# A change to a kernel

A Trainium2 kernel in raw Bass. Each change is traced through the code before it is run; then its result is given, and at the end why.

## The inputs

The reference program's inputs, by name, type and shape:

~~~text
x: float32 [128, 128, 128]
adj: float32 [128, 128, 128]
nodemask: float32 [128, 128]
L0_gnn_W1: float32 [5, 128, 256]
L0_gnn_b1: float32 [5, 256]
L0_gnn_W2: float32 [5, 256, 128]
L0_gnn_b2: float32 [5, 128]
L0_gnn_fusion_w: float32 [5]
L0_ffn_Wg: float32 [8, 128]
L0_ffn_bg: float32 [8]
L0_ffn_W1: float32 [8, 512, 128]
L0_ffn_b1: float32 [8, 512]
L0_ffn_W2: float32 [8, 128, 512]
L0_ffn_b2: float32 [8, 128]
L1_gnn_W: float32 [128, 128]
L1_gnn_b: float32 [128]
L1_ffn_sW1: float32 [128, 128]
L1_ffn_sb1: float32 [128]
L1_ffn_sW2: float32 [128, 128]
L1_ffn_sb2: float32 [128]
L1_ffn_sW3: float32 [128, 128]
L1_ffn_sb3: float32 [128]
L1_ffn_eW1: float32 [4, 128, 128]
L1_ffn_eb1: float32 [4, 128]
L1_ffn_eW2: float32 [4, 128, 64]
L1_ffn_eb2: float32 [4, 64]
L1_ffn_eW3: float32 [4, 64, 128]
L1_ffn_eb3: float32 [4, 128]
L1_ffn_gW: float32 [128, 4]
L1_ffn_gb: float32 [4]
~~~

## The kernel

This version passes the check below. Parts that the changes do not touch are left out, as marked.

~~~python
import numpy as np
import concourse.bass as bass
from concourse import mybir
from contextlib import ExitStack
F32 = mybir.dt.float32
F16 = mybir.dt.float16
F32R = mybir.dt.float32r
I32 = mybir.dt.int32
ALU = mybir.AluOpType
ACT = mybir.ActivationFunctionType
AX = mybir.AxisListType
P = 128
B = 128
N = P
D = P
R = 4
W = R * P
# ... lines 18 to 28 left out
HC = H0 // P
# ... lines 30 to 36 left out
E1 = 4
# ... lines 38 to 40 left out
def consts():
# ... lines 42 to 47 left out
    before = (i[:, None] < i[None, :]).astype(np.float32)
# ... lines 49 to 53 left out
        np.broadcast_to(np.arange(P, dtype=np.float32), (P, P)),
# ... lines 55 to 59 left out
        np.broadcast_to(np.arange(P, dtype=np.float32), (P, P)),
        np.broadcast_to(np.arange(NCOL, dtype=np.float32), (P, NCOL)),
    ], axis=1).astype(np.float16)
    selp = np.zeros((2 * R * E1, R, 2, P), np.float32)
    for k in range(R):
        for e in range(E1):
            selp[k * E1 + e::R * E1, k, e // 2, (e % 2) * 64:(e % 2) * 64 + 64] = 1
# ... lines 67 to 71 left out
def build(nc, x_tok, x_grp, a_grp, w_grp, fus, wg, bg, w_exp, a_t, w_gcn, b_gcn, mask_t,
          w_s, b_s, e_w1, e_w2, e_w3, b_e, b_out, gw, gb, cf_d, ch_d, sel_d, selp_d, out):
    xln_d = nc.dram_tensor("xln_scratch", (B * N, D), F32, kind="Internal").ap()
    y_d = nc.dram_tensor("expert_rows_scratch", (NTP * TILE, D), F32, kind="Internal").ap()
    c_d = [nc.dram_tensor(f"group_rows_scratch{g}", (GB[g] * R * GPT[g] * GN[g], D), F32, kind="Internal").ap()
           for g in range(len(GROUPS))]
    top = ExitStack()
    with top:
        def alloc(ctx, name, shape, dt=F32):
            return ctx.enter_context(nc.sbuf_tensor(name, shape, dt))
        def bank(ctx, name, shape, dt=F32):
            return ctx.enter_context(nc.psum_tensor(name, shape, dt))
        def sem(name):
            return top.enter_context(nc.semaphore(name))
# ... lines 86 to 122 left out
        with ExitStack() as ctx:
# ... lines 124 to 143 left out
            yt = alloc(ctx, "yt", [P, W])
            ht = alloc(ctx, "ht", [P, 2, W])
# ... lines 146 to 151 left out
            p_t = bank(ctx, "p_t", [P, R, D])
            p_h = [bank(ctx, f"p_h{c}", [P, W]) for c in range(2)]
# ... lines 154 to 176 left out
            h_done = sem("g_h_done")
# ... lines 178 to 185 left out
            with nc.Block() as block:
                @block.sync
                def _(sp):
# ... lines 189 to 194 left out
                    def store(j):
                        g, b = batch_of[j]
                        rows = GPT[g] * GN[g]
                        dst = c_d[g][b * R * rows:(b + 1) * R * rows, :].rearrange("(k r) d -> r k d", r=rows)
                        sp.wait_ge(orl_ready, j + 1)
                        sp.dma_start(dst, orl[j % 2][0:rows, :, :]).then_inc(stored[j % 2], 16)
# ... lines 201 to 242 left out
                def _(act):
# ... lines 244 to 247 left out
                    def body(i, p, first, middle, back):
                        j = i + p
                        q = 1 - p
                        if middle:
                            act.wait_ge(t_done, j)
                            nc.scalar.activation(yt[:, :], p_t[:, :, :].rearrange("p r d -> p (r d)"), ACT.Copy)\
                              .then_inc(yt_ready, 1)
                            for c in range(2):
                                act.wait_ge(h_done, 2 * j + c - 1)
                                nc.scalar.activation(ht[:, c, :], p_h[c][:, :], ACT.Relu,
# ... lines 258 to 265 left out
                def _(pe):
                    def body(i, p, first, middle, back):
# ... lines 268 to 289 left out
                        if middle:
                            pe.wait_ge(ys_ready, j)
                            for k in range(R):
                                last = nc.tensor.transpose(p_t[:, k, :], ys[:, k, :], ident)
# ... lines 294 to 302 left out
                        if middle:
                            pe.wait_ge(w_loaded[q], 8 * i + 16 if p else 8 * i)
                            pe.wait_ge(yt_ready, j)
                            for c in range(2):
                                nc.tensor.matmul(p_h[c][:, :], wj[q][:, c * P:(c + 1) * P], yt[:, :],
                                                 start=True, stop=True).then_inc(h_done, 1)
# ... lines 309 to 312 left out
                def _(dve):
# ... lines 314 to 317 left out
                    nc.vector.tensor_scalar(fe[:, :], fw[:, :], fm[:, 0:1], None, ALU.subtract).then_inc(fus_s, 1)
# ... lines 319 to 331 left out
                    def body(i, p, first, middle, back):
# ... lines 333 to 374 left out
                        if first:
# ... lines 376 to 383 left out
                            for k in range(R):
                                last = nc.vector.tensor_scalar(xs[p][:, k, :], xg[p][:, k, :], mv[p][:, k, 0:1],
                                                               dsc[p][:, k:k + 1], ALU.subtract, ALU.mult)
# ... lines 387 to 400 left out
        with ExitStack() as ctx:
# ... lines 402 to 413 left out
            xt = alloc(ctx, "gxt", [P, 2, W])
            p_sel = [bank(ctx, f"p_sel{p}", [P, RG, D]) for p in range(2)]
            p_t = [bank(ctx, f"p_gt{h}", [P, R, D]) for h in range(2)]
# ... lines 417 to 432 left out
            with nc.Block() as block:
# ... lines 434 to 471 left out
                def _(act):
                    def body(i, p, first, second, third, last_):
                        j = i + p
                        if third:
# ... lines 476 to 485 left out
                            for h in range(2):
                                act.wait_ge(t_done, 2 * j - 3 + h)
                                nc.scalar.activation(xt[:, h, :], p_t[h][:, :, :].rearrange("p r d -> p (r d)"),
                                                     ACT.Copy).then_inc(xt_ready, 1)
                    turns4(act, NB, body)
                @block.tensor
                def _(pe):
                    def body(i, p, first, second, third, last_):
# ... lines 494 to 512 left out
                        if third:
                            for h in range(2):
                                pe.wait_ge(xl_ready, 2 * j - 3 + h)
                                for k in range(R):
                                    last = nc.tensor.transpose(p_t[h][:, k, :], xl[p][:, h * R + k, :], ident)
# ... lines 518 to 558 left out
        with ExitStack() as ctx:
# ... lines 560 to 610 left out
            with nc.Block() as block:
# ... lines 612 to 619 left out
                def _(act):
                    iota = ch[:, CH_I:CH_I + P].unsqueeze(2).to_broadcast([P, P, TB])
                    nc.scalar.activation(iota_l[:, :, :], iota, ACT.Copy).then_inc(iota_set, 1)
                    iota = ch[:, CH_H:CH_H + NCOL].unsqueeze(2).to_broadcast([P, NCOL, TB])
                    nc.scalar.activation(iota_c[:, :, :], iota, ACT.Copy).then_inc(iota_set, 1)
                    act.wait_ge(dif_ready, 1)
                    nc.scalar.activation(dif[:, :], dif[:, :], ACT.Exp).then_inc(exp_done, 1)
                    def times_node(m, p):
                        act.wait_ge(hot_s, m + 1)
                        for k in range(2):
                            last = nc.scalar.activation(lp[p][k][:, :, :], hot[k][:, :, :], ACT.Copy,
# ... lines 631 to 672 left out
                def _(dve):
# ... lines 674 to 679 left out
                    flat = lambda t: t[:, :, :].rearrange("p b e -> p (b e)")
                    src = lg
                    for k in range(2):
# ... lines 683 to 690 left out
                        if k == 0:
                            step(nc.vector.scalar_tensor_tensor(flat(lg), flat(mask[0]), BIG, flat(lg),
# ... lines 693 to 695 left out
                    nc.vector.tensor_tensor(dif[:, :], top_s[1][:, :], top_s[0][:, :], ALU.subtract)\
# ... lines 697 to 773 left out
        ws = alloc(top, "ws", [P, 3 * P])
        bs = alloc(top, "bs", [P, 2])
        w1 = alloc(top, "w1", [P, E1, P])
        w2 = alloc(top, "w2", [P, E1, P // 2])
        w3 = alloc(top, "w3", [P, 2, D])
        be = alloc(top, "be", [P, E1 + 2])
        vraw = alloc(top, "vraw", [KV, R, D])
        gws = alloc(top, "gws", [P, E1])
        gbs = alloc(top, "gbs", [P, E1])
        selraw = alloc(top, "selraw", [2 * R * E1, R, 2, P])
        c_loaded = sem("l_consts_loaded")
        NC = 13
        with ExitStack() as ctx:
# ... lines 787 to 790 left out
            xh = [alloc(ctx, f"exh{p}", [P, W], F32R) for p in range(2)]
            xl = [alloc(ctx, f"exl{p}", [P, W], F32R) for p in range(2)]
            hr = [alloc(ctx, f"ehr{k}", [P, W]) for k in range(2)]
            hh = alloc(ctx, "ehh", [P, HC, W], F32R)
            hl = alloc(ctx, "ehl", [P, HC, W], F32R)
            yt = [alloc(ctx, f"eyt{p}", [P, W]) for p in range(2)]
# ... lines 797 to 799 left out
            p_h = [bank(ctx, f"p_eh{c}", [P, W]) for c in range(HC)]
            p_y = [bank(ctx, f"p_ey{p}", [P, W]) for p in range(2)]
# ... lines 802 to 811 left out
            h_done = sem("e_h_done")
# ... lines 813 to 821 left out
            with nc.Block() as block:
                @block.sync
                def _(sp):
                    for dst, src in ((wgcn[:, :], w_gcn), (bgcn[:, :], b_gcn), (maskt[:, :], mask_t),
                                     (ws[:, :], w_s), (bs[:, :], b_s), (w1[:, :, :], e_w1), (w2[:, :, :], e_w2),
                                     (w3[:, :, :], e_w3), (be[:, :], b_e), (vraw[:, :, :], b_out),
                                     (gws[:, :], gw), (gbs[:, :], gb), (selraw[:, :, :, :], selp_d)):
                        sp.dma_start(dst, src).then_inc(c_loaded, 16)
                    dst = y_d.rearrange("(t p) d -> p t d", p=P)
                    with sp.Fori(0, NTP - 1, 2) as i:
                        for p in range(2):
                            sp.wait_ge(yo_ready, i + p + 1)
                            sp.dma_start(dst[:, bass.ds((i + p) * R, R), :], yo[p][:, :, :]).then_inc(stored[p], 16)
# ... lines 835 to 855 left out
                def _(act):
                    def evacuate(j, p):
                        act.wait_ge(x_done, j + 1)
                        nc.scalar.activation(xh[p][:, :], p_x[:, :, :].rearrange("p r d -> p (r d)"), ACT.Copy)\
                          .then_inc(xh_ready, 1)
                    def hidden(j, p, c):
                        act.wait_ge(h_done, HC * j + c + 1)
                        act.wait_ge(hl_ready, HC * j + c + 1)
                        nc.scalar.activation(hr[c % 2][:, :], p_h[c][:, :], ACT.Relu, bias=bc[p][:, c:c + 1])\
                          .then_inc(hr_ready, 1)
                        act.wait_ge(hr_ready, HC * j + c + 1)
                        nc.scalar.activation(hh[:, c, :], hr[c % 2][:, :], ACT.Copy).then_inc(hh_ready, 1)
                    def turned(j, i, p):
                        act.wait_ge(yo_done, j + 1)
                        act.wait_ge(stored[p], 8 * i + 1)
                        nc.scalar.activation(yo[p][:, :, :], p_yo[:, :, :], ACT.Copy).then_inc(yo_ready, 1)
# ... lines 872 to 891 left out
                def _(pe):
# ... lines 893 to 897 left out
                    def parts(dst, w_hi, w_lo, a_hi, a_lo, start, stop):
                        nc.tensor.matmul(dst, w_hi, a_hi, start=start, stop=False)
                        nc.tensor.matmul(dst, w_hi, a_lo, start=False, stop=False)
                        return nc.tensor.matmul(dst, w_lo, a_hi, start=False, stop=stop)
                    def up(j, p, c):
                        parts(p_h[c][:, :], wh[p][:, cols1(c)], wl[p][:, cols1(c)], xh[p][:, :], xl[p][:, :],
                              True, True).then_inc(h_done, 1)
# ... lines 905 to 917 left out
                    def turn(i, p, after, before):
# ... lines 919 to 922 left out
                        up(j, p, 0)
                        if before:
                            down(j - 1, q, 2)
                        up(j, p, 1)
# ... lines 927 to 936 left out
                        up(j, p, 2)
# ... lines 938 to 941 left out
                        up(j, p, 3)
# ... lines 943 to 949 left out
                    turn(NTP - 2, 0, True, True)
                    turn(NTP - 2, 1, False, True)
                    down(NTP - 1, 1, 2)
                    down(NTP - 1, 1, 3)
                    transpose_y(NTP - 1, 1)
                @block.vector
                def _(dve):
                    dve.sem_inc(stored[0], 1)
                    dve.sem_inc(stored[1], 1)
                    dve.sem_inc(hl_ready, 2)
                    def take(j, p, w, half, ready):
                        cols = slice(half * H0, (half + 1) * H0)
                        nc.vector.tensor_copy(wh[p][:, cols], w[:, cols]).then_inc(wh_ready, 1)
                        dve.wait_ge(wh_ready, 2 * j + half + 1)
                        nc.vector.tensor_tensor(wl[p][:, cols], w[:, cols], wh[p][:, cols].bitcast(F32),
                                                ALU.subtract).then_inc(ready, 1)
                    def of_tile(j):
                        e = dve.value_load(texp[0:1, bass.ds(j, 1)], min_val=0, max_val=E0 - 1)
                        return wall[:, bass.ds(e, 1), :].rearrange("p a w -> p (a w)")
                    def take_1(j, p, w):
                        nc.vector.tensor_copy(bc[p][:, :], w[:, WW:EW])
                        take(j, p, w, 0, w1_ready)
                    def x_lo(j, p):
                        dve.wait_ge(xh_ready, j + 1)
                        nc.vector.tensor_tensor(xl[p][:, :], p_x[:, :, :].rearrange("p r d -> p (r d)"),
                                                xh[p][:, :].bitcast(F32), ALU.subtract).then_inc(xl_ready, 1)
                    def h_lo(j, c):
                        dve.wait_ge(hh_ready, HC * j + c + 1)
                        nc.vector.tensor_tensor(hl[:, c, :], hr[c % 2][:, :], hh[:, c, :].bitcast(F32), ALU.subtract)\
                          .then_inc(hl_ready, 1)
                    def rows(j, p):
                        dve.wait_ge(y_done, j + 1)
                        nc.vector.tensor_scalar(yt[p][:, :], p_y[p][:, :], bc[p][:, HC:HC + 1], None,
                                                ALU.add).then_inc(yt_ready, 1)
                    def turn(i, p, after, before):
                        j = i + p
                        q = 1 - p
                        if after and before:
                            w = of_tile(j + 1)
                        h_lo(j, 0)
                        if before:
                            rows(j - 1, q)
                        if after and before:
                            dve.wait_ge(yt_ready, j)
                            take_1(j + 1, q, w)
                        h_lo(j, 1)
                        if after:
                            x_lo(j + 1, q)
                        h_lo(j, 2)
                        if after and before:
                            take(j + 1, q, w, 1, w2_ready)
                        h_lo(j, 3)
                    for t in range(2):
                        w = of_tile(t)
                        take_1(t, t, w)
                        take(t, t, w, 1, w2_ready)
                    x_lo(0, 0)
                    turn(0, 0, True, False)
                    turn(0, 1, True, True)
                    with dve.Fori(2, NTP - 3, 2) as i:
                        turn(i, 0, True, True)
                        turn(i, 1, True, True)
                    turn(NTP - 2, 0, True, True)
                    turn(NTP - 2, 1, False, True)
                    rows(NTP - 1, 1)
        with ExitStack() as ctx:
            NB = B // R
            vout = alloc(ctx, "vout", [KV, R, D], F32R)
            selp = alloc(ctx, "selp", [2 * R * E1, R, 2, P], F32R)
            ones = alloc(ctx, "ones_l", [P, 1])
            at = [alloc(ctx, f"at{p}", [P, R, P]) for p in range(2)]
            yg = [alloc(ctx, f"yg{p}", [P, 2, R, D]) for p in range(2)]
            idx = [alloc(ctx, f"idx{p}", [P, 2, R], I32) for p in range(2)]
            st = [alloc(ctx, f"st_l{k}", [P, R, 6]) for k in range(2)]
            mv = [alloc(ctx, f"mv_l{k}", [P, R, 2]) for k in range(2)]
            pre = [alloc(ctx, f"pre_l{k}", [P, 2 * R]) for k in range(2)]
            root = [alloc(ctx, f"root_l{k}", [P, 2 * R]) for k in range(2)]
            rd = alloc(ctx, "rd", [P, R])
            nb = [alloc(ctx, f"nb{k}", [P, R]) for k in range(2)]
            dm = alloc(ctx, "dm", [P, R])
# ... lines 1030 to 1035 stand in the diff
            he = [alloc(ctx, f"he{e}", [P, W]) for e in range(E1)]
            rp = [alloc(ctx, f"rp{k}", [P, W]) for k in range(2)]
            rc = [alloc(ctx, f"rc{k}", [P, W]) for k in range(2)]
            cw = alloc(ctx, "cw", [P, R, E1])
            cws = alloc(ctx, "cws", [P, P // (R * E1), R, E1], F32R)
            cwt = alloc(ctx, "cwt", [KV, P], F32R)
            outx = [alloc(ctx, f"outx{p}", [P, R, D]) for p in range(2)]
            sm = [alloc(ctx, f"sm{k}", [P, R, E1]) for k in range(6)]
            sv = [alloc(ctx, f"sv{k}", [P, R]) for k in range(8)]
            p_h = [bank(ctx, f"p_lh{k}", [P, W]) for k in range(2)]
            p_t = bank(ctx, "p_lt", [P, R, D])
            p_hl = bank(ctx, "p_hl", [P, R, D])
            p_ag = bank(ctx, "p_ag", [P, R, D])
            p_sm = bank(ctx, "p_sm", [P, 512])
            p_cb = bank(ctx, "p_cb", [P, R, D])
            p_out = bank(ctx, "p_out", [P, R, D])
            LG, CT = 16, P
            flat = lambda t: t[:, :, :].rearrange("p r d -> p (r d)")
            set_ = sem("l_set")
            v_s = sem("l_v_s")
            cw_s = sem("l_cw_s")
            a_loaded = pair("l_a_loaded")
            gathered = pair("l_gathered")
            idx_ready = sem("l_idx_ready")
            a_ready = sem("l_a_ready")
            x2_ready = sem("l_x2_ready")
            deg_done = sem("l_deg_done")
            pre_ready = [sem(f"l_pre_ready{k}") for k in range(2)]
            root_done = [sem(f"l_root_done{k}") for k in range(2)]
            nb_ready = [sem(f"l_nb_ready{k}") for k in range(2)]
            ln = [sem(f"l_norm_steps{k}") for k in range(2)]
            x3_ready = sem("l_x3_ready")
            rd_ready = sem("l_rd_ready")
            weigh = sem("l_weigh_steps")
            sx = sem("l_router_steps")
            xn_ready = [sem(f"l_xn_ready{k}") for k in range(2)]
# ... lines 1072 to 1077 stand in the diff
            gr_ready = sem("l_gr_ready")
            lg_done = sem("l_lg_done")
            d_ready = sem("l_d_ready")
            exp_done = sem("l_exp_done")
            cw_ready = sem("l_cw_ready")
            ct_done = sem("l_ct_done")
            cwt_ready = sem("l_cwt_ready")
            cb_done = sem("l_cb_done")
            h_done = sem("l_h_done")
            h_ready = sem("l_h_ready")
            rc_ready = sem("l_rc_ready")
            out_done = sem("l_out_done")
            out_ready = sem("l_out_ready")
            stored = pair("l_stored")
            SX = 17
            with nc.Block() as block:
                @block.sync
                def _(sp):
                    def load(j, p):
                        sp.dma_start(at[p][:, :, :], a_t[:, bass.ds(R * j, R), :]).then_inc(a_loaded[p], 16)
                    def store(j, p):
                        sp.wait_ge(out_ready, j + 2)
                        sp.dma_start(out.rearrange("b n d -> n b d")[:, bass.ds(R * j, R), :], outx[p][:, :, :])\
                          .then_inc(stored[p], 16)
                    load(0, 0)
                    load(1, 1)
                    sp.wait_ge(ag_done, 1)
                    load(2, 0)
                    with sp.Fori(0, NB - 5, 2) as i:
                        for p in range(2):
                            sp.wait_ge(ag_done, i + p + 2)
                            load(i + p + 3, 1 - p)
                            store(i + p, p)
                    sp.wait_ge(ag_done, NB - 2)
                    load(NB - 1, 1)
                    for j in range(NB - 4, NB):
                        store(j, j % 2)
                    for p in range(2):
                        sp.wait_ge(stored[p], 8 * NB + 1)
                @block.gpsimd
                def _(pool):
                    def gather(j, p):
                        nc.gpsimd.tensor_copy(idx[p][:, :, :], pos_i[:, :, bass.ds(R * j, R)]).then_inc(idx_ready, 1)
                        pool.wait_ge(idx_ready, j + 1)
                        pool.sem_inc(passed, 1)
                        for c in range(2):
                            for k in range(R):
                                pool.indirect_dma_start(
                                    out=yg[p][:, c, k, :], out_offset=None, in_=y_d,
                                    in_offset=bass.IndirectOffsetOnAxis(ap=idx[p][:, c, k:k + 1], axis=0))\
                                    .then_inc(gathered[p], 16)
                    def plus_one(j, p, n):
                        pool.wait_ge(a_loaded[p], n)
                        nc.gpsimd.tensor_tensor(at[p][:, :, :], at[p][:, :, :],
                                                ident.unsqueeze(1).to_broadcast([P, R, P]), ALU.add)\
                          .then_inc(a_ready, 1)
                    def roots(n, k):
                        pool.wait_ge(pre_ready[k], n)
                        w = (2 - k) * R
                        nc.gpsimd.tensor_tensor(root[k][:, 0:w], pre[k][:, 0:w], mhalf[:, 0:w], ALU.pow)\
                          .then_inc(root_done[k], 1)
                    gather(0, 0)
                    plus_one(0, 0, 16)
                    gather(1, 1)
                    plus_one(1, 1, 16)
                    roots(1, 0)
                    pool.wait_ge(x2_ready, 2)
                    gather(2, 0)
                    with pool.Fori(1, NB - 4, 2) as i:
                        for p in range(2):
                            j = i + p
                            plus_one(j + 1, p, 8 * i + 24)
                            roots(j, 1)
                            roots(j + 1, 0)
                            pool.wait_ge(x2_ready, 2 * j + 2)
                            gather(j + 2, 1 - p)
                    plus_one(NB - 2, 0, 8 * NB)
                    roots(NB - 3, 1)
                    roots(NB - 2, 0)
                    pool.wait_ge(x2_ready, 2 * (NB - 3) + 2)
                    gather(NB - 1, 1)
                    plus_one(NB - 1, 1, 8 * NB)
                    for j in (NB - 2, NB - 1):
                        roots(j, 1)
                        roots(j + 1, 0)
                    roots(NB, 1)
                @block.scalar
                def _(act):
                    act.sem_inc(stored[0], 1)
                    act.sem_inc(stored[1], 1)
                    act.wait_ge(set_, 2)
                    def relu(c, u, dst, bias):
                        act.wait_ge(h_done, 8 * c + u + 1)
                        nc.scalar.activation(dst, p_h[u % 2][:, :], ACT.Relu, bias=bias).then_inc(h_ready, 1)
                    def normalise(j, k, scale):
                        act.wait_ge(nb_ready[k], j + 1)
                        act.sem_inc(passed, 1)
                        for r in range(R):
                            last = nc.scalar.activation(
                                xn[k][:, r, :], xtok[:, bass.ds(R * j + r, 1), :].rearrange("p a d -> p (a d)"),
                                ACT.Identity, scale=scale[:, r:r + 1], bias=nb[k][:, r:r + 1])
                        last.then_inc(xn_ready[k], 1)
                    def body(i, p, first, middle, back):
                        j = i + p
                        if middle:
                            act.wait_ge(t_done, 2 * j - 1)
                            nc.scalar.activation(x3t[:, :], flat(p_t), ACT.Copy).then_inc(x3t_ready, 1)
                        if back:
                            relu(j - 2, 0, he[0][:, :], be[:, 0:1])
                            act.wait_ge(d_ready, 2 * j - 3)
                            nc.scalar.activation(sm[1][:, :, :], sm[1][:, :, :], ACT.Exp).then_inc(exp_done, 1)
                            relu(j - 2, 1, he[1][:, :], be[:, 1:2])
                        if middle:
                            act.wait_ge(ag_done, j)
                            for k in range(R):
                                last = nc.scalar.activation(gr[:, k, :], p_ag[:, k, :], ACT.Relu, scale=dm[:, k:k + 1])
                            last.then_inc(gr_ready, 1)
                        if back:
                            relu(j - 2, 2, he[2][:, :], be[:, 2:3])
                            relu(j - 2, 3, he[3][:, :], be[:, 3:4])
                            act.wait_ge(d_ready, 2 * j - 2)
                            nc.scalar.activation(sv[4][:, :], sv[4][:, :], ACT.Exp).then_inc(exp_done, 1)
                            relu(j - 2, 4, hs[0][:, :], bs[:, 0:1])
                            relu(j - 2, 5, rp[0][:, :], be[:, E1:E1 + 1])
                            relu(j - 2, 6, rp[1][:, :], be[:, E1 + 1:E1 + 2])
                            act.wait_ge(ct_done, j - 1)
                            nc.scalar.activation(cwt[0:3 * R * E1, :], p_sm[0:3 * R * E1, CT:CT + P], ACT.Copy)\
                              .then_inc(cwt_ready, 1)
                            relu(j - 2, 7, hs[1][:, :], bs[:, 1:2])
                        if middle:
# ... lines 1208 to 1213 stand in the diff
                @block.tensor
                def _(pe):
                    def product(c, u, mms):
                        pe.wait_ge(h_ready, 8 * c + u + 1)
                        for dst, lhs, rhs in mms:
                            last = nc.tensor.matmul(dst, lhs, rhs, start=True, stop=True)
                        last.then_inc(h_done, 1)
                    def spread(dst, pair_):
                        for k in range(R):
# ... lines 1223 to 1230 stand in the diff
                                       (p_h[u % 2][64:128, :], w2[:, a + 1, :], he[a + 1][:, :])])
                    def body(i, p, first, middle, back):
                        j = i + p
                        c = j - 2
                        q = 1 - p
                        if middle:
                            pe.wait_ge(xn_ready[0], j)
                            for k in range(R):
# ... lines 1239 to 1245 stand in the diff
                                last = nc.tensor.matmul(p_hl[:, k, :], x3t[:, k * P:(k + 1) * P], wgcn[:, :],
                                                        start=True, stop=True)
                            last.then_inc(hl_done, 1)
                        if first:
                            if back:
                                pe.wait_ge(sx, SX * c + 1)
                            pe.wait_ge(a_ready, j + 1)
                            for k in range(R):
                                last = nc.tensor.matmul(p_sm[:, k:k + 1], at[p][:, k, :], ones[:, :],
# ... lines 1255 to 1261 stand in the diff
                                last = nc.tensor.matmul(p_ag[:, k, :], at[q][:, k, :], gg[:, k, :],
# ... lines 1263 to 1271 stand in the diff
                            product(c, 7, [(p_h[1][:, :], ws[:, P:2 * P], hs[0][:, :])])
                            pe.wait_ge(cw_ready, j - 1)
                            nc.tensor.transpose(p_sm[:, CT:CT + P],
                                                cws[:, :, :, :].rearrange("p c r e -> p (c r e)").bitcast(F32),
                                                ident).then_inc(ct_done, 1)
                            pe.wait_ge(cwt_ready, j - 1)
                            spread(p_cb, 0)
                            spread(p_hl, 1)
                            pe.wait_ge(out_ready, c + 1)
                            nc.tensor.matmul(flat(p_out), cwt[:, :], flat(vout), start=True, stop=False)
                            pe.wait_ge(h_ready, 8 * c + 10)
                            for k in range(R):
                                nc.tensor.matmul(p_out[:, k, :], hs[1][:, k * P:(k + 1) * P], ws[:, 2 * P:3 * P],
                                                 start=False, stop=False)
                        if middle:
                            pe.wait_ge(xn_ready[1], j)
                            for k in range(R):
                                last = nc.tensor.transpose(p_t[:, k, :], xn[1][:, k, :], ident)
                            last.then_inc(t_done, 1)
                        if back:
                            for u in range(2):
                                pe.wait_ge(rc_ready, 2 * c + u + 1)
                                for k in range(R):
                                    last = nc.tensor.matmul(p_out[:, k, :], rc[u][:, k * P:(k + 1) * P], w3[:, u, :],
                                                            start=False, stop=(u == 1 and k == R - 1))
                            last.then_inc(out_done, 1)
                        if middle:
                            pe.wait_ge(x4t_ready, j)
                            for k in range(R):
                                last = nc.tensor.matmul(p_sm[:, LG + k * E1:LG + (k + 1) * E1],
# ... lines 1302 to 1307 stand in the diff
                    dve.sem_inc(h_ready, 2)
                    dve.sem_inc(out_ready, 1)
                    nc.vector.memset(ones[:, :], 1.0).then_inc(set_, 1)
                    nc.vector.memset(outx[1][:, 0, :], 1.0)
                    nc.vector.memset(outx[0][:, 0, :], 0.0).then_inc(v_s, 1)
                    dve.wait_ge(v_s, 1)
                    nc.vector.tensor_copy(cwt[:, :], outx[1][0:KV, 0, :])
                    nc.vector.tensor_copy(cws[:, :, :, :].rearrange("p c r e -> p (c r e)"), outx[0][:, 0, :])\
                      .then_inc(set_, 1)
                    nc.vector.tensor_copy(selp[:, :, :, :], selraw[:, :, :, :])
                    nc.vector.tensor_copy(vout[:, :, :], vraw[:, :, :]).then_inc(v_s, 1)
                    dve.wait_ge(v_s, 2)
                    for a, b in ((32, 64), (96, 97)):
# ... lines 1321 to 1326 stand in the diff
                    def largest(src, v):
                        return nc.vector.tensor_reduce(v[:, :], src[:, :, :], AX.X, ALU.max)
                    def same(dst, src, v):
                        return nc.vector.tensor_tensor(dst[:, :, :], src[:, :, :], over(v), ALU.is_equal)
                    def times(dst, src, w):
                        return nc.vector.tensor_tensor(dst[:, :, :], src[:, :, :], w, ALU.mult)
                    def body(i, p, first, middle, back):
                        j = i + p
                        b = j - 1
                        def router(ins):
                            ins.then_inc(sx, 1)
                        def after(n):
                            dve.wait_ge(sx, SX * (j - 2) + n)
                        def choice(c, r):
                            ins = nc.vector.scalar_tensor_tensor(row(j, r), yg[p][:, c, r, :],
                                                                 prob[:, c, bass.ds(R * j + r, 1)], row(j, r),
                                                                 ALU.mult, ALU.add)
                            if r == R - 1:
                                ins.then_inc(x2_ready, 1)
                        def gcn_rows(r):
                            ins = nc.vector.scalar_tensor_tensor(gg[:, r, :], bgcn[:, :],
                                                                 root[0][:, R + r:R + r + 1], p_hl[:, r, :],
                                                                 ALU.mult, ALU.add)
                            if r == R - 1:
                                ins.then_inc(gg_ready, 1)
                        def stats(n, k, r):
                            ins = nc.vector.bn_stats(st[k][:, r, :], row(n, r))
# ... lines 1354 to 1359 stand in the diff
                                                           gbs[:, :].unsqueeze(1).to_broadcast([P, R, E1]), ALU.add))
                        if first:
                            dve.wait_ge(gathered[p], 64 * i + 128)
                            choice(0, 0)
                        if back:
                            after(1)
                            router(largest(sm[0], sv[0]))
                        if first:
                            choice(0, 1)
                        if back:
                            after(2)
                            nc.vector.tensor_tensor(sm[1][:, :, :], sm[0][:, :, :], over(sv[0]), ALU.subtract)\
                              .then_inc(d_ready, 1)
                        if first:
                            choice(0, 2)
                        if middle:
                            dve.wait_ge(hl_done, j)
                            gcn_rows(0)
                            gcn_rows(1)
                        if back:
                            dve.wait_ge(exp_done, 2 * j - 3)
                            router(nc.vector.tensor_reduce(sv[1][:, :], sm[1][:, :, :], AX.X, ALU.add))
                        if middle:
                            gcn_rows(2)
                        if back:
                            after(3)
                            router(nc.vector.reciprocal(sv[1][:, :], sv[1][:, :]))
                        if middle:
                            gcn_rows(3)
                        if back:
                            after(4)
                            router(times(sm[2], sm[1], over(sv[1])))
                        if first:
                            choice(0, 3)
                        if back:
                            after(5)
                            router(largest(sm[2], sv[2]))
                        if first:
                            dve.wait_ge(deg_done, j + 1)
                            nc.vector.tensor_scalar(pre[0][:, R:2 * R], p_sm[:, 0:R], 1e-8, None, ALU.add)
                            dve.wait_ge(x2_ready, 2 * j + 1)
                            choice(1, 0)
                        if back:
                            after(6)
                            router(same(sm[4], sm[2], sv[2]))
                        if first:
                            choice(1, 1)
                        if back:
                            after(7)
                            router(times(sm[4], sm[4], pri))
                        if first:
                            choice(1, 2)
                        if back:
                            after(8)
                            router(largest(sm[4], sv[7]))
                        if first:
                            choice(1, 3)
                        if back:
                            after(9)
                            router(same(sm[3], sm[4], sv[7]))
                        if first:
                            dve.wait_ge(x2_ready, 2 * j + 2)
                            dve.sem_inc(passed, 1)
                            stats(j, 0, 0)
                        if back:
                            after(10)
                            router(nc.vector.scalar_tensor_tensor(flat(sm[2]), flat(sm[3]), BIG, flat(sm[2]),
                                                                  ALU.mult, ALU.add))
                        if first:
                            stats(j, 0, 1)
                        if back:
                            after(11)
                            router(largest(sm[2], sv[3]))
                        if middle:
                            dve.wait_ge(gr_ready, j)
                            batch = xtok[:, bass.ds(R * b, R), :]
                            nc.vector.tensor_tensor(batch, batch, gr[:, :, :], ALU.add).then_inc(x3_ready, 1)
                        if back:
                            after(12)
                            nc.vector.tensor_tensor(sv[4][:, :], sv[3][:, :], sv[2][:, :], ALU.subtract)\
# ... lines 1440 to 1500 left out
                        if back:
                            dve.wait_ge(cw_s, 2 * j - 2)
                            nc.vector.tensor_tensor(cws[:, 1, :, :], cw[:, :, :], cws[:, 0, :, :].bitcast(F32),
                                                    ALU.subtract).then_inc(cw_ready, 1)
# ... lines 1505 to 1512 left out
                        if back:
                            dve.wait_ge(h_ready, 8 * j - 8)
                            dve.wait_ge(cb_done, 2 * j - 3)
                            nc.vector.tensor_tensor(rc[0][:, :], rp[0][:, :], flat(p_cb), ALU.mult)\
                              .then_inc(rc_ready, 1)
                        if back:
                            dve.wait_ge(h_ready, 8 * j - 7)
                            dve.wait_ge(cb_done, 2 * j - 2)
                            nc.vector.tensor_tensor(rc[1][:, :], rp[1][:, :], flat(p_hl), ALU.mult)\
# ... lines 1522 to 1537 left out
def layout(x, adj, nodemask, L0_gnn_W1, L0_gnn_b1, L0_gnn_W2, L0_gnn_b2, L0_gnn_fusion_w, L0_ffn_Wg, L0_ffn_bg,
# ... lines 1539 to 1565 left out
        np.zeros((P, E0, 1), f)], axis=2)
    b_out = np.zeros((KV, R, D), f)
    for k in range(R):
        for c in range(3):
            b_out[(c * R + k) * E1:(c * R + k + 1) * E1, k, :] = L1_ffn_eb3
# ... lines 1571 to 1596 left out
~~~

## The check

Each version is built for the chip and then run in the instruction-level simulator with its race detector on. The run must end, and the outputs must be finite and agree with the reference within bounds. A version can fail by a data race, a semaphore race, a deadlock, NaN or inf, wrong values, a read of memory that it has not written, or a refusal by the build. The simulator fills memory that was never written with NaN and refuses most reads of bytes that still belong to an earlier tile.

## Change 1, to the kernel above

~~~diff
--- before.py
+++ after.py
@@ -1030,6 +1030,10 @@
             xn = [alloc(ctx, f"xn{k}", [P, R, D]) for k in range(2)]
             x3t = alloc(ctx, "x3t", [P, W])
             x4t = alloc(ctx, "x4t", [P, W])
+            x4h = alloc(ctx, "x4h", [P, W], F32R)
+            x4l = alloc(ctx, "x4l", [P, W], F32R)
+            w1h = alloc(ctx, "w1h", [P, E1 + 1, P], F32R)
+            w1l = alloc(ctx, "w1l", [P, E1 + 1, P], F32R)
             gg = alloc(ctx, "gg", [P, R, D])
             gr = alloc(ctx, "gr", [P, R, D])
             hs = [alloc(ctx, f"hs{k}", [P, W]) for k in range(2)]
@@ -1072,6 +1076,10 @@
             t_done = sem("l_t_done")
             x3t_ready = sem("l_x3t_ready")
             x4t_ready = sem("l_x4t_ready")
+            x4h_ready = sem("l_x4h_ready")
+            x4l_ready = sem("l_x4l_ready")
+            w1_s = sem("l_w1_s")
+            w1_split = sem("l_w1_split")
             hl_done = sem("l_hl_done")
             gg_ready = sem("l_gg_ready")
             ag_done = sem("l_ag_done")
@@ -1208,6 +1216,8 @@
                             normalise(j - 1, 1, root[1])
                             act.wait_ge(t_done, 2 * j)
                             nc.scalar.activation(x4t[:, :], flat(p_t), ACT.Copy).then_inc(x4t_ready, 1)
+                            act.wait_ge(x4t_ready, j)
+                            nc.scalar.activation(x4h[:, :], x4t[:, :], ACT.Copy).then_inc(x4h_ready, 1)
                         if first:
                             normalise(j, 0, rd)
                     turns3(act, NB, body)
@@ -1223,8 +1233,12 @@
                             last = nc.tensor.matmul(dst[:, k, :], selp[:, k, pair_, :], cwt[0:2 * R * E1, :],
                                                     start=True, stop=True)
                         last.then_inc(cb_done, 1)
-                    def up(c, e):
-                        product(c, e, [(p_h[e % 2][:, :], w1[:, e, :], x4t[:, :])])
+                    def up(c, u, e):
+                        pe.wait_ge(h_ready, 8 * c + u + 1)
+                        dst = p_h[u % 2][:, :]
+                        nc.tensor.matmul(dst, w1h[:, e, :], x4h[:, :], start=True, stop=False)
+                        nc.tensor.matmul(dst, w1h[:, e, :], x4l[:, :], start=False, stop=False)
+                        nc.tensor.matmul(dst, w1l[:, e, :], x4h[:, :], start=False, stop=True).then_inc(h_done, 1)
                     def second(c, u, pair_):
                         a = 2 * pair_
                         product(c, u, [(p_h[u % 2][0:64, :], w2[:, a, :], he[a][:, :]),
@@ -1239,7 +1253,8 @@
                                 last = nc.tensor.transpose(p_t[:, k, :], xn[0][:, k, :], ident)
                             last.then_inc(t_done, 1)
                         if back:
-                            up(c, 0)
+                            pe.wait_ge(x4l_ready, j - 1)
+                            up(c, 0, 0)
                         if middle:
                             pe.wait_ge(x3t_ready, j)
                             for k in range(R):
@@ -1255,7 +1270,7 @@
                                                         start=True, stop=True)
                             last.then_inc(deg_done, 1)
                         if back:
-                            up(c, 1)
+                            up(c, 1, 1)
                         if middle:
                             pe.wait_ge(gg_ready, j)
                             for k in range(R):
@@ -1263,9 +1278,9 @@
                                                         start=True, stop=True)
                             last.then_inc(ag_done, 1)
                         if back:
-                            up(c, 2)
-                            up(c, 3)
-                            product(c, 4, [(p_h[0][:, :], ws[:, 0:P], x4t[:, :])])
+                            up(c, 2, 2)
+                            up(c, 3, 3)
+                            up(c, 4, E1)
                         if back:
                             second(c, 5, 0)
                             second(c, 6, 1)
@@ -1302,6 +1317,7 @@
                                                         x4t[:, k * P:(k + 1) * P], gws[:, :], start=True, stop=True)
                             last.then_inc(lg_done, 1)
                     pe.wait_ge(set_, 4)
+                    pe.wait_ge(w1_split, 1)
                     turns3(pe, NB, body)
                 @block.vector
                 def _(dve):
@@ -1321,6 +1337,12 @@
                         hi = vout[a:b, :, :].bitcast(F32)
                         nc.vector.tensor_tensor(vout[a:b, :, :], vraw[a:b, :, :], hi, ALU.subtract)\
                           .then_inc(set_, 1)
+                    nc.vector.tensor_copy(w1h[:, 0:E1, :], w1[:, :, :])
+                    nc.vector.tensor_copy(w1h[:, E1, :], ws[:, 0:P]).then_inc(w1_s, 1)
+                    dve.wait_ge(w1_s, 1)
+                    nc.vector.tensor_tensor(w1l[:, 0:E1, :], w1[:, :, :], w1h[:, 0:E1, :].bitcast(F32), ALU.subtract)
+                    nc.vector.tensor_tensor(w1l[:, E1, :], ws[:, 0:P], w1h[:, E1, :].bitcast(F32), ALU.subtract)\
+                      .then_inc(w1_split, 1)
                     pri = cf[:, CF_PRI + E0 - E1:CF_PRI + E0].unsqueeze(1).to_broadcast([P, R, E1])
                     over = lambda v: v[:, :].unsqueeze(2).to_broadcast([P, R, E1])
                     row = lambda j, r: xtok[:, bass.ds(R * j + r, 1), :].rearrange("p a d -> p (a d)")
@@ -1354,6 +1376,9 @@
                             if r == R - 1:
                                 ins.then_inc(ln[k], 1)
                         if back:
+                            dve.wait_ge(x4h_ready, j - 1)
+                            nc.vector.tensor_tensor(x4l[:, :], x4t[:, :], x4h[:, :].bitcast(F32), ALU.subtract)\
+                              .then_inc(x4l_ready, 1)
                             dve.wait_ge(lg_done, j - 1)
                             router(nc.vector.tensor_tensor(sm[0][:, :, :],
                                                            p_sm[:, LG:LG + R * E1].rearrange("p (r e) -> p r e", e=E1),
~~~

### Trace

1. The diff, hunk by hunk.
- Allocations: `x4h`, `x4l` as [128, 512] F32R; `w1h`, `w1l` as [128, 5, 128] F32R.
- Semaphores: `x4h_ready`, `x4l_ready`, `w1_s`, `w1_split`.
- ScalarE `middle`: after the `x4t` copy, waits `x4t_ready >= j` and copies `x4t` into `x4h`, incrementing `x4h_ready`.
- `up(c, u, e)`: waits `h_ready`, then three accumulating F32R matmuls into `p_h[u % 2]`.
- TensorE `back`: `x4l_ready >= j - 1` before `up(c, 0, 0)`.
- `up(c, 1, 1)` renamed arguments.
- `up(c, 2, 2)`, `up(c, 3, 3)`; `up(c, 4, E1)` replaces the `ws[:, 0:P]` product.
- TensorE prologue waits `w1_split >= 1`.
- VectorE prologue splits `w1` and `ws[:, 0:P]` into `w1h`/`w1l` through `w1_s`.
- VectorE `back`: waits `x4h_ready >= j - 1`, writes `x4l = x4t - x4h`, increments `x4l_ready`.

2. Trip structure. `turns3` is left out. From the printed counts (`x4t_ready >= j` in `middle`, `c = j - 2` in `back`), with NB = 32, `middle` runs j = 1..32 and `back` runs j = 2..33. After `middle` at trip j, `x4t_ready` and `x4h_ready` equal j. `back` at j = 2 waits `x4h_ready >= 1` and raises `x4l_ready` to 1; TensorE waits `x4l_ready >= 1`. At j = 17 both waits are 16; at j = 33 both are 32, the final counts. The counts agree.

3. Space and legality. Per partition: 2 × 2048 + 2 × 2560 = 9216 bytes more. The total cannot be formed, since `xtok` and other allocations are left out; the same holds for the semaphore total, which grows by four. ScalarE and VectorE write F32R tiles in SBUF; matmuls take F32R on both operands, with K = 128, M = 128, N = 512, and write 512 fp32 values, one bank. The tensor_tensor inputs all start at partition 0. No PSUM operand is added outside TensorE. Nothing printed is illegal.

4. Prologue reads. Are `w1` and `ws` loaded before VectorE reads them? They come by DMA on `c_loaded` in the previous block, together with `selraw` and `vraw`, which VectorE reads just above. The wait on `c_loaded` is in lines left out, so this is not settled by the printed text. `w1h[:, 0:4]` and `w1h[:, 4]` are both written before `dve.wait_ge(w1_s, 1)`; the increment sits on the second copy, and the Trainium skill, "PSUM — Partial Sum Buffer", gives VectorE a strict FIFO queue, with engine-attached increments firing on completion. All five slabs of `w1l` precede `w1_split`, and `pe.wait_ge(w1_split, 1)` guards TensorE. Index `E1` = 4 lies inside the five slabs.

5. `x4h` write after `x4t` write on ScalarE: `act.wait_ge(x4t_ready, j)` follows the increment to j, so the same-engine read-after-write is closed. VectorE's read of `x4t` and `x4h` at trip j waits `x4h_ready >= j - 1`, the copy of trip j - 1. TensorE's wait `x4l_ready >= j - 1` covers `x4l` and, through VectorE's wait, `x4h`.

6. Overwrite of `x4h` and `x4t` at ScalarE trip j against readers of batch j - 2. TensorE reads `x4h` in `up(c, 0..4)` of trip j. ScalarE waits `t_done >= 2 * j`, incremented by the `xn[1]` transposes, which follow all five `up` calls in TensorE's body. The same skill page states that matmuls start and complete in program order, and a transpose is a matmul. At j = 2: `t_done >= 4` comes after `up(0, 4, 4)`. VectorE's read in `x4l` at trip j precedes `x4l_ready = j - 1`, which TensorE awaits before `up(c, 0, 0)`, hence before that same `t_done`. At j = 1 no reader exists. Both overwrites are ordered.

7. Overwrite of `x4l` at VectorE trip j against TensorE's reads at trip j - 1. VectorE waits `x4h_ready >= j - 1`; ScalarE produced it after `t_done >= 2(j - 1)`, which follows TensorE's `up` calls of trip j - 1. At j = 3: `x4h_ready = 2` needs `t_done = 4`, after `up(0, ·)`. At j = 33: `x4h_ready = 32` needs `t_done = 64`, after `up(30, ·)`. VectorE's own earlier write to `x4l` lies on the same chain.

8. Is there a cycle? TensorE trip j: `xn[0]` transposes need `xn_ready[0] >= j`, from ScalarE `first` at trip j - 1. Then `x4l_ready >= j - 1` needs VectorE at the head of trip j. VectorE reaching it needs the end of trip j - 1, whose printed waits (`h_ready >= 8j' - 7`, `cb_done`, with j' = j - 1) are met within trip j - 1 of ScalarE and TensorE; the next line already waited `lg_done >= j - 1`, TensorE's last act of trip j - 1. `x4h_ready = j - 1` needs only `t_done >= 2(j - 1)` and `x4t_ready`, both trip j - 1. ScalarE's `normalise(j - 1, 0, rd)` follows the new copy and adds no wait on trip j. VectorE's later waits in trip j (`hl_done`, `exp_done`) come after the `x4l` increment. Part of VectorE's tail is left out. No printed wait points forward.

9. Semaphore races. Can an increment run ahead of a pending wait? `x4h_ready` reaches j only after `t_done >= 2j`, which follows TensorE's wait on `x4l_ready = j - 1`, which follows VectorE's wait for j - 1. `x4l_ready` reaches j only after `x4h_ready = j`, after TensorE passed its wait for j - 1. `x4t_ready`: ScalarE's own wait precedes its next increment in program order. `w1_s` and `w1_split` are incremented once. Each wait is met by one increment.

10. Removed waits. The old `product` waited `h_ready >= 8c + u + 1` and incremented `h_done` once; the new `up` keeps both. For u = 4, c = 0: wait 5, which is the preset 2 plus relus 0, 1, 2, freeing `p_h[0]`. `h_done` still counts eight per batch. The old read of `x4t` was covered by the prior trip's `x4t_ready` wait; the new reads use `x4l_ready`.

11. Accumulation and values. `start=True` on the first matmul clears the bank's bits and overwrites all 128 × 512 elements; the other two add. `p_h[0]` and `p_h[1]` are full banks, and no other matmul sits between the three. The sum is hi·hi + hi·lo + lo·hi; the dropped lo·lo term is second order in the F32R rounding. The exact F32R width the Trainium skill does not say. Slab 4 holds `ws[:, 0:P]`, the operand the old product used, so `hs[0]` is unchanged in meaning.

12. Weighing. No printed line yields a race, cycle or wrong operand. The riskiest new access is ScalarE's overwrite of the single-buffered `x4h` and `x4t` while VectorE and TensorE still use the previous batch; `act.wait_ge(t_done, 2 * j)`, chained through `pe.wait_ge(x4l_ready, j - 1)`, closes it. What remains open is the 9216 bytes and four semaphores against unseen totals. The forecast is a pass.

Verdict before the run: it passes the check (chance of passing: 82 in 100).

### Result

The version passed the check. It also gave the right result on a Trainium2 chip.

## Why change 1 passed

A near version failed with a data race:

~~~text
PsumBankConflict: PSUM bank conflict (core 0): DVE READ(p_lt) and the earlier Activation READ(p_lt) both use PSUM bank 2, partitions 0-31, and nothing orders them: the earlier instruction is Activation instruction #995 and engine DVE is only synchronized with Activation instructions through #994.
Prior Instruction I-3281 : ACT Activation out=[dt.float32@x4t_set:[[512, 128], [1, 512]]] in=[dt.float32@p_lt_set:[[512, 128], [1, 512]], 0, 1, 0] func=ActivationFunctionType.Copy  update:S[l_x4t_ready]++1
[cut]
~~~

From that version to this one:

~~~diff
--- before.py
+++ after.py
@@ -1216,6 +1216,7 @@
                             normalise(j - 1, 1, root[1])
                             act.wait_ge(t_done, 2 * j)
-                            nc.scalar.activation(x4h[:, :], flat(p_t), ACT.Copy).then_inc(x4h_ready, 1)
                             nc.scalar.activation(x4t[:, :], flat(p_t), ACT.Copy).then_inc(x4t_ready, 1)
+                            act.wait_ge(x4t_ready, j)
+                            nc.scalar.activation(x4h[:, :], x4t[:, :], ACT.Copy).then_inc(x4h_ready, 1)
                         if first:
                             normalise(j, 0, rd)
@@ -1249,6 +1250,4 @@
                         if middle:
                             pe.wait_ge(xn_ready[0], j)
-                            if back:
-                                pe.wait_ge(x4l_ready, j - 1)
                             for k in range(R):
                                 last = nc.tensor.transpose(p_t[:, k, :], xn[0][:, k, :], ident)
@@ -1379,5 +1378,5 @@
                         if back:
                             dve.wait_ge(x4h_ready, j - 1)
-                            nc.vector.tensor_tensor(x4l[:, :], flat(p_t), x4h[:, :].bitcast(F32), ALU.subtract)\
+                            nc.vector.tensor_tensor(x4l[:, :], x4t[:, :], x4h[:, :].bitcast(F32), ALU.subtract)\
                               .then_inc(x4l_ready, 1)
                             dve.wait_ge(lg_done, j - 1)
~~~

The exposed place is the split of the transposed batch into `x4h` and `x4l` while its source sits in the PSUM tile `p_t` (`p_lt`). This version takes both added readers of that bank away: ScalarE copies `flat(p_t)` into `x4t`, and both halves are then formed from `x4t` in SBUF. `act.wait_ge(x4t_ready, j)` orders the `x4h` copy behind the `x4t` write, so `dve.wait_ge(x4h_ready, j - 1)` covers both inputs of the `x4l` subtraction.

The near version read the `xn[1]` transposes in `flat(p_t)` three times: into `x4h` (incrementing `x4h_ready`), into `x4t`, and on VectorE for `x4l`. VectorE waited on `x4h_ready` alone, which fires one ScalarE instruction before the `x4t` copy. The message shows that gap: DVE is synchronized through #994, and #995 is I-3281, out `x4t_set`, in `p_lt_set`, bank 2. The DVE instruction is cut; the `x4l` subtraction is the only DVE read of `p_t` that the diff takes out.

The rule is in the message and in the Trainium skill, "PSUM — Partial Sum Buffer": two engines on one bank and quadrant collide, read against read included, and colliding readers get wrong data. The two agree. In the original kernel the `x4t` copy was safe from this conflict with VectorE because no printed VectorE line reads that `p_t`.

Overwrites of `x4t` and `x4h` are held by `act.wait_ge(t_done, 2 * j)`, behind `pe.wait_ge(x4l_ready, j - 1)`. The chip run gave the right result; no chip run of the near version is shown.

The trace in hindsight. Steps 5 to 7 decided it, with step 3's "No PSUM operand is added outside TensorE", the fact that keeps VectorE off `p_t`; the trace noted it without naming the bank conflict it avoids. The counts hold: 9216 bytes, both waits 32 at j = 33, `h_ready >= 5` for u = 4, c = 0. Step 2 inferred the trip ranges without `turns3`; step 4 left the `c_loaded` wait unseen; step 8 lacked part of VectorE's tail; step 11 did not know the F32R width. The build and runs settle space, the semaphore total, the weight load order, deadlock and accuracy.

To carry over. When a hi/lo split of a PSUM tile is spread over ScalarE and VectorE, list every reader of that bank and check that the second engine is ordered behind the last ScalarE read of it, since two engines' unordered reads of one bank and quadrant collide too. Also check which operand, PSUM or its SBUF copy, each new line takes.
